# A change to a kernel

A Trainium2 kernel in raw Bass. Each change is traced through the code before it is run; then its result is given, and at the end why.

## The inputs

From the reference program:

~~~python
kernel_name = 'mk_perceiver_d1_seqx_r2_7116a6'
~~~

The reference program's inputs, by name, type and shape:

~~~text
x: float32 [1, 512, 512]
ctx_1024: float32 [1, 8192, 512]
L0_xattn_gamma_x: float32 [512]
L0_xattn_beta_x: float32 [512]
L0_xattn_gamma_l: float32 [512]
L0_xattn_beta_l: float32 [512]
L0_xattn_Wq: float32 [512, 512]
L0_xattn_Wkv: float32 [512, 1024]
L0_xattn_Wo: float32 [512, 512]
L0_attn_Wq: float32 [8, 512, 512]
L0_attn_bq: float32 [8, 512]
L0_attn_Wk: float32 [8, 512, 512]
L0_attn_bk: float32 [8, 512]
L0_attn_Wv: float32 [8, 512, 512]
L0_attn_bv: float32 [8, 512]
L0_attn_Wo: float32 [8, 512, 512]
L0_attn_bo: float32 [8, 512]
L0_attn_ln1_s: float32 [8, 512]
L0_attn_ln1_b: float32 [8, 512]
L0_attn_Wf1: float32 [8, 512, 2048]
L0_attn_bf1: float32 [8, 2048]
L0_attn_Wf2: float32 [8, 2048, 512]
L0_attn_bf2: float32 [8, 512]
L0_attn_ln2_s: float32 [8, 512]
L0_attn_ln2_b: float32 [8, 512]
L0_ffn_controller: float32 [512, 16, 4]
L0_ffn_f1: float32 [512, 16, 4, 64]
L0_ffn_f2: float32 [16, 4, 64, 512]
L0_ffn_bias: float32 [16, 4, 64]
~~~

## The kernel

This version passes the check below. Parts that the changes do not touch are left out, as marked.

~~~python
from contextlib import ExitStack
import numpy as np
import concourse.bass as bass
from concourse import mybir
F32 = mybir.dt.float32
F16 = mybir.dt.float16
BF16 = mybir.dt.bfloat16
ALU = mybir.AluOpType
ACT = mybir.ActivationFunctionType
AX_X = mybir.AxisListType.X
P = 128
TOK = 512
D = 512
TT = TOK // P
CH = D // P
HD = 64
PAIRS = D // (2 * HD)
CTX = 8192
BLK = 512
CTX_BLOCKS = CTX // BLK
KB = CTX_BLOCKS + TOK // BLK
SUB = BLK // P
BLOCKS = PAIRS * KB
EPS_OUTER = 1e-5
EPS_XATTN = 1e-5
# ... lines 26 to 36 left out
def km_rows(pair):
    return [(slice(HD * e + 32 * half, HD * e + 32 * half + 32), (slice(HD * pair + 32 * e, HD * pair + 32 * e + 32), half))
            for e in range(2) for half in range(2)]
# ... lines 40 to 46 left out
def product3(pe, out, lhs, rhs, first, last, **kw):
    (lh, ll), (rh, rl) = lhs, rhs
    pe.matmul(out, lh, rh, start=first, stop=False, **kw)
    pe.matmul(out, lh, rl, start=False, stop=False, **kw)
    return pe.matmul(out, ll, rh, start=False, stop=last, **kw)
def latents_phase(k):
    nc = k.nc
    sems = []
    with ExitStack() as ctx:
        def sb(name, shape, dt):
            return ctx.enter_context(nc.sbuf_tensor(name, shape, dt))
        def sem(name):
            sems.append(nc.alloc_semaphore(name))
            return sems[-1]
        wkv = slots(k.wt_hi, 4, 4, F32, 2 * D)
        wkv_g = slots(k.wt_hi, 8, 4, F32, 2 * D)
        wkv_hi = slots(k.wt_lo, 4, 2, F16, 2 * D)
        wkv_lo = slots(k.wt_lo, 2, 2, BF16, 2 * D)
        wq, z = (rows(k.h_lo, 8 * n, 8).rearrange("p (c n) -> p c n", n=D) for n in range(2))
        lat_t = slots(k.wt_lo, 6, 2, F32, D)
        raw, xn = [k.stage[:, u] for u in range(2)], k.stage[:, 2]
# ... lines 68 to 84 stand in the diff
        tp_ready, lat_done, lat_hi_done, lat_lo_done = (sem(n) for n in (
            "tp_ready", "lat_done", "lat_hi_done", "lat_lo_done"))
        w_hi_done, w_lo_done, w_scaled, wg_hi_done, wg_lo_done, beta_done = (sem(n) for n in (
# ... lines 88 to 104 stand in the diff
                for rows, tile in km_rows(0):
                    sp.dma_start(k.km[1][rows, :], kt_hi[tile[0], tile[1], :]).then_inc(km_in, 16)
                for g in range(PAIRS):
                    sp.dma_start(k.k_store(0, CTX_BLOCKS, g), kt_hi[:, g, :]).then_inc(stored, 16)
                sp.wait_ge(lo_copied, 2 * PAIRS + PAIRS)
# ... lines 110 to 119 stand in the diff
                g.memset(k.ident[:], 0.0).then_inc(zeroed, 1)
                g.memset(k.ident16[:], 0.0).then_inc(zeroed, 1)
                g.memset(k.neg_half[:], -0.5).then_inc(consts, 1)
                g.memset(k.ones[:], 1.0).then_inc(consts, 1)
                pool.wait_ge(zeroed, 2)
                for m in (k.ident, k.ident16):
# ... lines 126 to 174 stand in the diff
                    for s in range(2):
                        rows = slice(HD * s, HD * (s + 1))
                        v.scalar_tensor_tensor(out=k.q_lo[0:HD, 2 * p + s, :], in0=mm[p % 4][rows, :],
                                               scalar=HD ** -0.5, in1=k.q_hi[rows, 2 * p + s, :],
                                               op0=ALU.mult, op1=ALU.subtract).then_inc(lo_copied, 1)
                for p in range(PAIRS):
# ... lines 181 to 211 stand in the diff
                        for half in range(2):
                            a.activation(k.q_hi[HD * half:HD * (half + 1), 2 * p + s, :],
                                         mm[p % 4][HD * s:HD * (s + 1), :], ACT.Copy,
                                         scale=HD ** -0.5).then_inc(hi_copied, 1)
                for p in range(PAIRS):
                    act.wait_ge(mm_ready, PAIRS + p + 1)
                    a.activation(kt_hi[:, p, :], mm[p % 4][:], ACT.Copy).then_inc(hi_copied, 1)
                    act.wait_ge(w_scaled, p + 1)
                    a.activation(k.wg_hi[:, p, :], wkv_g[:, p, :], ACT.Copy).then_inc(wg_hi_done, 1)
# ... lines 221 to 246 stand in the diff
                        cols = slice(p * P, (p + 1) * P)
# ... lines 248 to 260 stand in the diff
                    else:
                        pe.wait_ge(bias_copied, t - 1)
                    for c in range(CH):
                        rows = slice(t * P, (t + 1) * P)
# ... lines 265 to 276 stand in the diff
        def sb(name, shape, dt):
            return ctx.enter_context(nc.sbuf_tensor(name, shape, dt))
        def sem(name):
            return ctx.enter_context(nc.semaphore(name))
        def pb(name, shape, dt):
            return ctx.enter_context(nc.psum_tensor(name, shape, dt))
# ... lines 283 to 292 stand in the diff
        tp = [pb(f"c_tp{n}", [P, BLK], F32) for n in range(2)]
        pj = [pb(f"c_pj{n}", [P, BLK], F32) for n in range(4)]
        mx = pb("c_mx", [P, 2, BLK], F32)
        maxima = k.pmax[:].rearrange("p (s q) b -> p s (q b)", s=2)
        raw_in = [sem(f"c_raw_in{u}") for u in range(2)]
        tab_in = [sem(f"c_tab_in{u}") for u in range(2)]
        km_in = [sem(f"c_km_in{u}") for u in range(4)]
        stored = k.stored
        stats_done, mv_done, var_done, rstd_done, norm_done = (sem(n) for n in (
            "c_stats_done", "c_mv_done", "c_var_done", "c_rstd_done", "c_norm_done"))
        tp_ready, xt_hi_done, xt_lo_done = (sem(n) for n in ("c_tp_ready", "xt_hi_done", "xt_lo_done"))
        k_ready, k_mult, k_added, k_hi_done, k_lo_done = (sem(n) for n in (
            "k_ready", "k_mult", "k_added", "k_hi_done", "k_lo_done"))
        v_ready, v_copied = sem("v_ready"), sem("c_v_copied")
        mx_ready, mx_done = sem("c_mx_ready"), sem("c_mx_done")
        passed = sem("c_passed")
        units, w_in, w_hi, w_lo = (nc.alloc_semaphore(n) for n in ("c_units", "c_w_in", "c_w_hi", "c_w_lo"))
        k.spare_semaphores += [units, w_in, w_hi, w_lo]
        hi_pieces, lo_pieces = (w[:].rearrange("p a c n -> p (a c) n") for w in (k.wt_hi, k.wt_lo))
        ctx_v = k.ctx.rearrange("(b t p) d -> b p t d", p=P, t=SUB)
        tab_v = k.rope.rearrange("p s (b n) -> b p s n", n=BLK)
        HALF_BLOCKS = CTX_BLOCKS // 2
        STORES = 16 * (2 * PAIRS + 1)
        k.stores = STORES * HALF_BLOCKS
        KM_IN = 16 * len(km_rows(0))
# ... lines 318 to 325 left out
        def is_first(i):
            return isinstance(i, int) and i == 0
# ... lines 328 to 344 left out
        with nc.Block() as block:
            @block.sync
            def _(sp):
                def load_raw(i, u):
                    sp.dma_start(raw[u], ctx_v[2 * i + u]).then_inc(raw_in[u], 16)
                def load_tab(i, u):
                    sp.dma_start(tab[u][:], tab_v[2 * i + u]).then_inc(tab_in[u], 16)
                def load_km(slot, u, pair):
                    for rows_, (part, m) in km_rows(pair):
                        sp.dma_start(km[slot][rows_, :], kt[u][part, 0, m, :]).then_inc(km_in[slot], 16)
                def store_keys(i, u, hl, tile):
                    sp.dma_start(k.k_store(hl, 2 * i + u, tile), kt[u][:, hl, tile, :]).then_inc(stored[u], 16)
# ... lines 357 to 359 left out
                def body(i, u):
                    b = 2 * i + u
                    sp.wait_ge(k_hi_done, 4 * b + 2)
                    sp.sem_inc(passed, 1)
                    if not is_zero(b):
                        sp.wait_ge(mx_ready, earlier_units(b))
                        sp.sem_inc(passed, 1)
# ... lines 367 to 369 left out
                    for hl, done in enumerate((k_hi_done, k_lo_done)):
                        if hl:
                            sp.wait_ge(done, 4 * b + 2)
                            sp.sem_inc(passed, 1)
                        for tile in range(2):
                            store_keys(i, u, hl, tile)
                    for hl, done in enumerate((k_hi_done, k_lo_done)):
                        sp.wait_ge(done, 4 * b + 4)
                        sp.sem_inc(passed, 1)
                        for tile in range(2, 4):
                            store_keys(i, u, hl, tile)
                    if not before_end(i, u, 1):
                        sp.wait_ge(w_lo, 4 * EARLY_CHUNKS)
                        for n in range(2):
                            sp.wait_ge(stored[n], STORES * (HALF_BLOCKS - 1))
                            k.load_k(sp, 0, n, n)
                    if before_end(i, u, 2):
                        sp.wait_ge(k_mult, 8 * b + 8)
                        sp.sem_inc(passed, 1)
                        load_tab(*after(i, u, 2))
                    if before_end(i, u, 3):
                        sp.wait_ge(norm_done, SUB * b + SUB)
                        sp.sem_inc(passed, 1)
                        load_raw(*after(i, u, 3))
                    sp.wait_ge(v_copied, SUB * b + SUB)
                    sp.sem_inc(passed, 1)
                    sp.dma_start(k.v_store(b), vo[u]).then_inc(stored[u], 16)
# ... lines 397 to 402 stand in the diff
                for u in range(2):
                    sp.wait_ge(km_in[u], KM_IN * HALF_BLOCKS)
                    sp.wait_ge(km_in[2 + u], KM_IN)
            @block.gpsimd
            def _(pool):
                g = nc.gpsimd
# ... lines 409 to 415 stand in the diff
                        pool.wait_ge(k_mult, 8 * b + 4 * n + 3)
                        g.tensor_tensor(a_cos[n], a_cos[n], b_sin[n], ALU.subtract).then_inc(k_added, 1)
                        pool.wait_ge(k_mult, 8 * b + 4 * n + 4)
                        g.tensor_tensor(b_cos[n], b_cos[n], a_sin[n], ALU.add).then_inc(k_added, 1)
                    def key_low(n):
                        for m, turned in enumerate((a_cos[n], b_cos[n])):
                            tile = 2 * n + m
                            pool.wait_ge(k_hi_done, 4 * b + tile + 1)
                            if not is_first(i) and tile == 0:
                                pool.wait_ge(stored[u], STORES * i)
                            g.tensor_tensor(kt[u][:, 1, tile, :], turned, kt[u][:, 0, tile, :],
                                            ALU.subtract).then_inc(k_lo_done, 1)
# ... lines 428 to 430 left out
                    if before_end(i, u, 2):
                        rstd_of(b + 2)
                    if has_pieces(i, u):
                        for n in range(4):
                            pool.wait_ge(w_hi, 4 * i + n - 3)
                            g.tensor_tensor(lo_pieces[:, piece_at(i, n), :], k.res[:, n:n + 1, :],
                                            hi_pieces[:, piece_at(i, n), :], ALU.subtract).then_inc(w_lo, 1)
                over_blocks(pool, body)
            @block.vector
            def _(dve):
                v = nc.vector
                def norm_stats(i, u):
                    b = 2 * i + u
                    if not (is_first(i) and u == 1):
                        dve.wait_ge(raw_in[u], 16 * i)
                    if not (is_first(i) and u == 1):
                        dve.wait_ge(norm_done, SUB * (b - 1))
                    for t in range(SUB):
                        v.bn_stats(stats[:, t, :], raw[u][:, t, :]).then_inc(stats_done, 1)
                    dve.wait_ge(stats_done, SUB * b)
                    dve.sem_inc(passed, 1)
                    for t in range(SUB):
                        v.bn_aggr(mv[:, t, :], stats[:, t, :]).then_inc(mv_done, 1)
                    dve.wait_ge(mv_done, SUB * b)
                    v.tensor_scalar(var_eps[:], mv[:, :, 1], EPS_XATTN, None, ALU.add).then_inc(var_done, 1)
                def normalise(i, u):
                    b = 2 * i + u
                    dve.wait_ge(rstd_done, b)
                    dve.wait_ge(tp_ready, CH * b)
                    for t in range(SUB):
                        v.tensor_scalar(xn[:, t, :], raw[u][:, t, :], mv[:, t, 0:1], rstd[:, t:t + 1],
                                        ALU.subtract, ALU.mult).then_inc(norm_done, 1)
                def low(i, u, c):
                    b = 2 * i + u
                    dve.wait_ge(xt_hi_done, CH * b + c + 1)
                    v.tensor_tensor(xt_lo[u][:, c, :], tp[c % 2][:], xt_hi[u][:, c, :],
                                    ALU.subtract).then_inc(xt_lo_done, 1)
                def products(i, u, tile):
# ... lines 469 to 476 left out
                    for out, trig in (first, second):
                        v.scalar_tensor_tensor(out=out, in0=pj[tile][:], scalar=k.bias_cols[:, tile:tile + 1],
                                               in1=tab[u][:, trig, :], op0=ALU.add, op1=ALU.mult).then_inc(k_mult, 1)
                def unit_max(index, at):
                    dve.wait_ge(mx_ready, index + 1)
# ... lines 482 to 490 stand in the diff
                        normalise(*after(i, u, 1))
                    if isinstance(i, int) and (i, u) == (HALF_BLOCKS - 1, 1):
                        dve.wait_ge(w_lo, 4 * EARLY_CHUNKS)
# ... lines 494 to 499 left out
                    for tile in range(TT):
                        products(i, u, tile)
                        unit_max(earlier_units(b) + tile, column(tile, CTX_BLOCKS if is_zero(b) else b - 1))
                    if before_end(i, u, 1):
                        low(*after(i, u, 1), 0)
                        low(*after(i, u, 1), 1)
                    late_max(0)
                    if before_end(i, u, 2):
                        norm_stats(*after(i, u, 2))
                    late_max(1)
                    if before_end(i, u, 1):
                        low(*after(i, u, 1), 2)
                    late_max(2)
                    if before_end(i, u, 1):
                        low(*after(i, u, 1), 3)
# ... lines 515 to 517 left out
            def _(act):
                a = nc.scalar
                def high(i, u, c):
                    b = 2 * i + u
                    act.wait_ge(tp_ready, CH * b + c + 1)
# ... lines 523 to 528 stand in the diff
                        act.wait_ge(km_in[2 + u], KM_IN)
                    a.activation(kt[u][:, 0, tile, :], (a_cos, b_cos)[tile % 2][tile // 2], ACT.Copy).then_inc(k_hi_done, 1)
                def values(i, u, t):
                    act.wait_ge(v_ready, SUB * (2 * i + u) + t + 1)
                    if not is_first(i) and t == 0:
# ... lines 534 to 541 stand in the diff
                    key_high(i, u, 0)
                    key_high(i, u, 1)
                    values(i, u, 0)
                    key_high(i, u, 2)
                    if more:
                        high(*nxt, 0)
                        high(*nxt, 1)
                    key_high(i, u, 3)
                    values(i, u, 1)
                    if more:
                        high(*nxt, 2)
                    values(i, u, 2)
                    if more:
                        high(*nxt, 3)
                    values(i, u, 3)
                    if has_pieces(i, u):
                        act.wait_ge(w_in, 16 * i)
                        for n in range(4):
                            a.activation(hi_pieces[:, piece_at(i, n), :], k.res[:, n:n + 1, :], ACT.Copy).then_inc(w_hi, 1)
                over_blocks(act, body)
            @block.tensor
            def _(pe):
                t_ = nc.tensor
                def transposes(i, u, c):
                    b = 2 * i + u
                    if not (is_first(i) and u == 0):
                        pe.wait_ge(norm_done, SUB * b)
                    if not (is_first(i) and u == 0 and c < 2):
                        pe.wait_ge(xt_lo_done, CH * b + c - 1)
                    for t in range(SUB):
                        m = t_.transpose(tp[c % 2][:, t * P:(t + 1) * P], xn[:, t, c * P:(c + 1) * P], k.ident[:])
                    m.then_inc(tp_ready, 1)
                def keys(i, u, tile):
                    b = 2 * i + u
                    pe.wait_ge(xt_lo_done, CH * b + CH)
                    if not is_zero(b):
                        pe.wait_ge(v_copied, SUB * (b - 1) + tile + 1)
                    cols = slice(tile * P, (tile + 1) * P)
                    for c in range(CH):
                        m = product3(t_, pj[tile][:], (k.wg_hi[:, c, cols], k.wg_lo[:, c, cols]),
                                     (xt_hi[u][:, c, :], xt_lo[u][:, c, :]), c == 0, c == CH - 1)
                    m.then_inc(k_ready, 1)
                def values(i, u, t):
                    pe.wait_ge(k_mult, 8 * (2 * i + u) + 2 * t + 2)
                    rows_ = slice(t * P, (t + 1) * P)
                    for c in range(CH):
                        m = product3(t_, pj[t][:], (xt_hi[u][:, c, rows_], xt_lo[u][:, c, rows_]),
                                     (k.wg_hi[:, c, D:], k.wg_lo[:, c, D:]), c == 0, c == CH - 1)
                    m.then_inc(v_ready, 1)
                def unit_max(index, pair, slot, j, loads):
                    if loads is not None:
                        pe.wait_ge(km_in[slot], KM_IN * loads)
                    if not (isinstance(index, int) and index == 0):
                        pe.wait_ge(mx_done, index)
                    for s in range(2):
                        part = slice(s * HD, (s + 1) * HD)
# ... lines 598 to 605 stand in the diff
                    nxt = after(i, u, 1)
                    late = late_pair(i, u)
                    def late_unit(j):
                        if late:
# ... lines 610 to 633 left out
def attention_phase(k):
# ... lines 635 to 640 left out
    with ExitStack() as ctx:
        def sb(name, shape, dt):
            return ctx.enter_context(nc.sbuf_tensor(name, shape, dt))
        def sem(name):
            return ctx.enter_context(nc.semaphore(name))
# ... lines 646 to 683 left out
        with nc.Block() as block:
            @block.sync
            def _(sp):
# ... lines 687 to 695 left out
                def block_done(p, b, n):
                    g = p * KB + b
                    at, to = two_on(p, b)
                    if at < PAIRS:
                        sp.wait_ge(scores_ready, SUB * (g + 1))
                        sp.sem_inc(passed, 1)
                        k.load_k(sp, at, to, n)
                    q, x = max_block(at, to)
                    if q < PAIRS:
                        sp.wait_ge(mx_ready, TT * (g + 1))
                        sp.sem_inc(passed, 1)
                        load_m(q, x, n)
                    if at < PAIRS:
                        sp.wait_ge(pv_done, P_BUFS + SUB * (g + 1))
                        sp.sem_inc(passed, 1)
# ... lines 711 to 715 left out
                for u in range(2):
                    sp.wait_ge(k.stored[u], k.stores)
# ... lines 718 to 731 left out
            def _(pool):
                g = nc.gpsimd
                pool.sem_inc(pool_summed, P_BUFS)
# ... lines 735 to 750 left out
            def _(dve):
# ... lines 752 to 773 left out
                def weight_low(p, b):
# ... lines 775 to 777 left out
                    v.tensor_tensor(lo_pieces[:, at, :], staged_pieces[:, bass.ds(n, 1), :],
                                    hi_pieces[:, at, :], ALU.subtract).then_inc(w_lo, 1)
# ... lines 780 to 896 left out
            def _(pe):
                t_ = nc.tensor
# ... lines 899 to 1020 left out
def layers_phase(k):
    nc = k.nc
    with ExitStack() as ctx:
        def sb(name, shape, dt):
            return ctx.enter_context(nc.sbuf_tensor(name, shape, dt))
        def sem(name):
            return ctx.enter_context(nc.semaphore(name))
# ... lines 1028 to 1031 left out
        xt_hi, xt_lo = k.xt_hi, k.xt_lo
# ... lines 1033 to 1042 left out
        res = k.res
# ... lines 1044 to 1050 left out
        stats = sb("l_stats", [P, TT, 6], F32)
        mv = sb("l_mv", [P, TT, 2], F32)
        var_eps = sb("l_var_eps", [P, TT], F32)
        rstd = sb("l_rstd", [P, TT], F32)
# ... lines 1055 to 1060 left out
        mm = [k.scores[n // 2][:, n % 2 * D:(n % 2 + 1) * D] for n in range(4)]
        tok = [pb(f"l_tok{n}", [P, D], F32) for n in range(2)]
        tp = [pb(f"l_tp{n}", [P, CH, P], F32) for n in range(2)]
# ... lines 1064 to 1068 left out
        vec_in, zeroed, cols_ready, cols_done, cur_done = (sem(n) for n in (
# ... lines 1070 to 1079 left out
        stats_done, mv_done, var_done, rstd_done, scaled, normed = (sem(n) for n in (
            "l_stats_done", "l_mv_done", "l_var_done", "l_rstd_done", "l_scaled", "normed"))
        tp_ready, xt_hi_done, xt_lo_done = (sem(n) for n in ("l_tp_ready", "l_xt_hi_done", "l_xt_lo_done"))
# ... lines 1083 to 1110 left out
        with nc.Block() as block:
# ... lines 1112 to 1177 left out
            def _(dve):
# ... lines 1179 to 1183 left out
                def low(m, t):
                    dve.wait_ge(xt_hi_done, m + 1)
                    v.tensor_tensor(xt_lo[:, :, t * P:(t + 1) * P], tp[t % 2][:], xt_hi[:, :, t * P:(t + 1) * P],
                                    ALU.subtract).then_inc(xt_lo_done, 1)
# ... lines 1188 to 1241 left out
                def row_low(t):
                    dve.wait_ge(row_hi_done, t + 1)
                    v.tensor_tensor(k.f_lo[:, t, :], res[:, t, :], k.f_hi[:, t, :], ALU.subtract).then_inc(row_lo_done, 1)
# ... lines 1245 to 1386 left out
            def _(act):
# ... lines 1388 to 1390 left out
                def high(m, t):
                    act.wait_ge(tp_ready, m + 1)
                    a.activation(xt_hi[:, :, t * P:(t + 1) * P], tp[t % 2][:], ACT.Copy).then_inc(xt_hi_done, 1)
# ... lines 1394 to 1499 left out
            def _(pe):
                t_ = nc.tensor
                def transposes(m, t, event=None):
                    pe.wait_ge(normed, (m if event is None else event) + 1)
                    if not (isinstance(m, int) and m < 2):
                        pe.wait_ge(xt_lo_done, m - 1)
                    for c in range(CH):
                        x = t_.transpose(tp[t % 2][:, c, :], res[:, t, c * P:(c + 1) * P], k.ident[:])
                    x.then_inc(tp_ready, 1)
# ... lines 1509 to 1603 left out
QUADS = EX * GROUPS // P
C_GROUP, C_HALF, C_TIE, C_COLS = 0, 8, 72, 88
def expert_phase(k):
# ... lines 1607 to 1610 left out
    with ExitStack() as ctx:
        def sb(name, shape, dt):
            return ctx.enter_context(nc.sbuf_tensor(name, shape, dt))
        def sem(name):
            return ctx.enter_context(nc.semaphore(name))
# ... lines 1616 to 1623 left out
        f_hi, f_lo = k.f_hi, k.f_lo
        ft_hi, ft_lo = k.xt_hi, k.xt_lo
        stats = sb("e_stats", [P, 6], F32)
        mv = sb("e_mv", [P, 2], F32)
        var_eps = sb("e_var_eps", [P, 1], F32)
        rstd = sb("e_rstd", [P, 1], F32)
# ... lines 1630 to 1638 left out
        inner = [k.stage[:, 2, n].rearrange("p (a n) -> p a n", a=8) for n in range(2)]
# ... lines 1640 to 1651 left out
        stats_done, mv_done, var_done, rstd_done, normed = (sem(n) for n in (
# ... lines 1653 to 1655 left out
        fr_hi_done, fr_lo_done, tp_ready, ft_hi_done, ft_lo_done = (sem(n) for n in (
# ... lines 1657 to 1662 left out
        back_ready, back_done, inter_ready, it_hi_done, it_lo_done, out_ready, out_added, stored = (sem(n) for n in (
# ... lines 1664 to 1670 left out
        with nc.Block() as block:
# ... lines 1672 to 1779 left out
            def _(act):
# ... lines 1781 to 1792 left out
                def back_copy(n):
# ... lines 1794 to 1796 left out
                    dst = back_early if n < QUADS // 4 else back_late
# ... lines 1798 to 1823 left out
                for q in range(QUADS):
# ... lines 1825 to 1827 left out
                    a.activation(it_hi[q % 2], work[q % 2][:], ACT.Copy).then_inc(it_hi_done, 1)
# ... lines 1829 to 1831 left out
            def _(pe):
                t_ = nc.tensor
# ... lines 1834 to 1844 left out
                def select(t):
# ... lines 1846 to 1848 left out
                    for c in range(CH):
# ... lines 1850 to 1855 left out
                        t_.matmul(out, f_lo[:, t, c * P:(c + 1) * P], rhs, start=False, stop=True).then_inc(sel_ready, 1)
# ... lines 1857 to 1869 left out
                t_.transpose(bias_bank[:, 0:EP], k.bias_rows[:], k.ident[0:EP, 0:EP]).then_inc(bias_ready, 1)
# ... lines 1871 to 1875 left out
                x.then_inc(tp_ready, 1)
# ... lines 1877 to 1933 left out
def perceiver_kernel(nc, args, out):
# ... lines 1935 to 1942 left out
    k.wq, k.wkv, k.xwo = args["L0_xattn_Wq"], args["L0_xattn_Wkv"], args["L0_xattn_Wo"]
# ... lines 1944 to 1957 left out
    k.v_store = lambda b: values_v[b]
# ... lines 1959 to 1965 left out
    with ExitStack() as ctx:
        def sb(name, shape, dt):
            return ctx.enter_context(nc.sbuf_tensor(name, shape, dt))
        k.x_sb = sb("x_sb", [P, TT, D], F32)
        k.ident = sb("ident", [P, P], F32)
        k.ident16 = sb("ident16", [P, P], F16)
        k.ones = sb("ones", [P, P], F32)
        k.neg_half = sb("neg_half", [P, 16], F32)
        k.res = sb("res", [P, TT, D], F32)
        k.wt_hi = sb("wt_hi", [P, CHUNKS, 4, D], F16)
        k.wt_lo = sb("wt_lo", [P, CHUNKS, 4, D], BF16)
        k.stage = sb("stage", [P, STAGES, 4, D], F32)
        k.xt_hi, k.f_hi = (sb(n, [P, CH, TOK], F16) for n in ("xt_hi", "f_hi"))
        k.xt_lo, k.f_lo = (sb(n, [P, CH, TOK], BF16) for n in ("xt_lo", "f_lo"))
# ... lines 1980 to 1983 left out
        with nc.sbuf_tensor("h_lo", [P, FT, TOK], BF16) as k.h_lo, ExitStack() as banks, ExitStack() as xattn:
            def xsb(name, shape, dt):
                return xattn.enter_context(nc.sbuf_tensor(name, shape, dt))
            k.o_hi, k.o_lo = k.h_lo[:, 0:PAIRS].bitcast(F16), k.h_lo[:, PAIRS:2 * PAIRS]
            k.q_hi = xsb("q_hi", [P, 2 * PAIRS, TOK], F16)
            k.q_lo = xsb("q_lo", [HD + 1, 2 * PAIRS, TOK], F16)
            k.wg_hi, k.wg_lo = slots(k.wt_hi, 0, 2, F16, 2 * D), slots(k.wt_lo, 0, 2, BF16, 2 * D)
            k.kt = [k.wt_hi[:, 4 - 2 * u:6 - 2 * u] for u in range(2)]
            k.bias_cols = xsb("kv_bias_cols", [P, 2 * CH], F32)
            k.ka = [k.res[:, n].bitcast(F16).rearrange("p (s n) -> p s n", s=2) for n in range(2)]
            k.kh = [k.res[:, 2 + n].bitcast(F16).rearrange("p (s n) -> p s n", s=2) for n in range(2)]
# ... lines 1995 to 2000 stand in the diff
            context_phase(k)
            k.scores = [banks.enter_context(nc.psum_tensor(f"scores{n}", [P, 2 * TOK], F32)) for n in range(2)]
            attention_phase(k)
# ... lines 2004 to 2046 left out
~~~

## The check

Each version is built for the chip and then run in the instruction-level simulator with its race detector on. The run must end, and the outputs must be finite and agree with the reference within bounds. A version can fail by a data race, a semaphore race, a deadlock, NaN or inf, wrong values, a read of memory that it has not written, or a refusal by the build. The simulator fills memory that was never written with NaN and refuses most reads of bytes that still belong to an earlier tile.

## Change 1, to the kernel above

~~~diff
--- before.py
+++ after.py
@@ -68,17 +68,23 @@
         wq_hi, wq_lo = k.f_hi, k.f_lo
         vecs = sb("vecs", [P, 4, CH], F32)
         beta_cols = sb("beta_cols", [P, CH, P], F32)
+        beta_hi = sb("beta_hi", [P, CH, P], F16)
+        beta_lo = sb("beta_lo", [P, CH, P], BF16)
         stats = sb("stats", [P, TT, 6], F32)
         mv = sb("mv", [P, TT, 2], F32)
         var_eps = sb("var_eps", [P, TT], F32)
         rstd = sb("rstd", [P, TT], F32)
+        var_out = sb("var_out", [P, TT], F32)
+        rstd_in = sb("rstd_in", [P, TT], F32)
         lat_hi, lat_lo = k.xt_hi, k.xt_lo
         kt_hi, kt_lo = k.kt[1][:, 0], k.kt[1][:, 1]
-        v_out = sb("v_out", [P, PAIRS, SUB, P], F32)
+        v_out = k.res[:].rearrange("p t d -> p (t d)").rearrange("p (a t d) -> p a t d", a=PAIRS, t=SUB)
         tp = [ctx.enter_context(nc.psum_tensor(f"tp{i}", [P, TOK], F32)) for i in range(2)]
         mm = [ctx.enter_context(nc.psum_tensor(f"mm{i}", [P, 512], F32)) for i in range(4)]
+        lat_bank = [tp[0][:], tp[1][:], mm[2][:], mm[3][:]]
         x_in = [sem(f"x_in{t}") for t in range(TT)]
-        w_in, vec_in, raw_in = sem("w_in"), sem("vec_in"), sem("raw_in")
+        wq_in, wkv_in, vec_in, raw_in = sem("wq_in"), sem("wkv_in"), sem("vec_in"), sem("raw_in")
+        inner, wq_lo_done = sem("inner"), sem("wq_lo_done")
         zeroed, consts = sem("zeroed"), sem("consts")
         stats_done, mv_done, var_done, rstd_done, norm_done = (sem(n) for n in (
             "stats_done", "mv_done", "var_done", "rstd_done", "norm_done"))
@@ -88,17 +94,17 @@
             "w_hi_done", "w_lo_done", "w_scaled", "wg_hi_done", "wg_lo_done", "beta_done"))
         mm_ready, hi_copied, lo_copied, v_copied, stored = (sem(n) for n in (
             "mm_ready", "hi_copied", "lo_copied", "v_copied", "stored"))
-        bias_copied, turned, cols_copied, km_in = (sem(n) for n in ("bias_copied", "bias_turned", "cols_copied", "km_in"))
+        bias_copied, km_in = sem("bias_copied"), sem("km_in")
         with nc.Block() as block:
             @block.sync
             def _(sp):
                 for t in range(TT):
                     sp.dma_start(k.x_sb[:, t, :], k.x[t * P:(t + 1) * P, :]).then_inc(x_in[t], 16)
+                sp.dma_start(wq, k.wq.rearrange("(c p) n -> p c n", p=P)).then_inc(wq_in, 16)
                 for n, v in enumerate((k.gamma_x, k.beta_x, k.gamma_l, k.beta_l)):
                     sp.dma_start(vecs[:, n, :], v.rearrange("(c p) -> p c", p=P),
                                  allow_slow_non_contiguous=True).then_inc(vec_in, 16)
-                sp.dma_start(wq, k.wq.rearrange("(c p) n -> p c n", p=P)).then_inc(w_in, 16)
-                sp.dma_start(wkv, k.wkv.rearrange("(c p) n -> p c n", p=P)).then_inc(w_in, 16)
+                sp.dma_start(wkv, k.wkv.rearrange("(c p) n -> p c n", p=P)).then_inc(wkv_in, 16)
                 for b in range(2):
                     sp.dma_start(raw[b], k.ctx.rearrange("(b t p) d -> b p t d", p=P, t=SUB)[b]).then_inc(raw_in, 16)
                 sp.wait_ge(hi_copied, 4 * PAIRS + PAIRS)
@@ -110,10 +116,7 @@
                 for g in range(PAIRS):
                     sp.dma_start(k.k_store(1, CTX_BLOCKS, g), kt_lo[:, g, :]).then_inc(stored, 16)
                 sp.wait_ge(v_copied, TT)
-                sp.dma_start(k.v_store(CTX_BLOCKS), v_out[:]).then_inc(stored, 16)
-                sp.wait_ge(km_in, 16 * len(km_rows(0)))
-                sp.wait_ge(stored, 16 * (2 * PAIRS + 1))
-                sp.wait_ge(raw_in, 32)
+                sp.dma_start(k.v_store(CTX_BLOCKS), v_out).then_inc(stored, 16)
             @block.gpsimd
             def _(pool):
                 g = nc.gpsimd
@@ -126,49 +129,70 @@
                     g.affine_select(out=m[:], in_=m[:], compare_op=ALU.not_equal, fill=1.0, base=0,
                                     pattern=[[-1, P]], channel_multiplier=1).then_inc(consts, 1)
                 pool.wait_ge(consts, 4)
-                for n in range(3):
-                    pool.wait_ge(var_done, n + 1)
-                    g.tensor_tensor(rstd[:], var_eps[:], k.neg_half[:, 0:TT], ALU.pow).then_inc(rstd_done, 1)
+                pool.wait_ge(var_done, 1)
+                g.tensor_tensor(rstd_in[:], var_eps[:], k.neg_half[:, 0:TT], ALU.pow).then_inc(rstd_done, 1)
+                pool.wait_ge(inner, 3)
+                g.tensor_tensor(rstd[:], var_out[:], k.neg_half[:, 0:TT], ALU.pow).then_inc(rstd_done, 1)
+                pool.wait_ge(wq_in, 16)
+                for c in range(CH):
+                    pool.wait_ge(w_hi_done, c + 1)
+                    g.tensor_tensor(wq_lo[:, c, :], wq[:, c, :], wq_hi[:, c, :], ALU.subtract).then_inc(wq_lo_done, 1)
+                for c in range(CH):
+                    pool.wait_ge(wg_hi_done, c + 1)
+                    g.tensor_tensor(k.wg_lo[:, c, :], wkv_g[:, c, :], k.wg_hi[:, c, :],
+                                    ALU.subtract).then_inc(wg_lo_done, 1)
+                    if c == 1:
+                        pool.wait_ge(var_done, 2)
+                        g.tensor_tensor(rstd[:], var_eps[:], k.neg_half[:, 0:TT], ALU.pow).then_inc(rstd_done, 1)
+                pool.wait_ge(var_done, 3)
+                g.tensor_tensor(k.c_rstd[:], k.c_var_eps[:], k.neg_half[:, 0:SUB], ALU.pow).then_inc(rstd_done, 1)
             @block.vector
             def _(dve):
                 v = nc.vector
-                def norm(n, src, dst, eps):
-                    for t in range(TT):
-                        if n == 0:
-                            dve.wait_ge(x_in[t], 16)
-                        if n == 1:
-                            dve.wait_ge(norm_done, t + 1)
-                        v.bn_stats(stats[:, t, :], src[:, t, :]).then_inc(stats_done, 1)
-                    dve.wait_ge(stats_done, TT * (n + 1))
-                    for t in range(TT):
-                        v.bn_aggr(mv[:, t, :], stats[:, t, :]).then_inc(mv_done, 1)
-                    dve.wait_ge(mv_done, TT * (n + 1))
-                    v.tensor_scalar(var_eps[:], mv[:, :, 1], eps, None, ALU.add).then_inc(var_done, 1)
-                    dve.wait_ge(rstd_done, n + 1)
-                    for t in range(TT):
-                        v.tensor_scalar(dst[:, t, :], src[:, t, :], mv[:, t, 0:1], rstd[:, t:t + 1],
-                                        ALU.subtract, ALU.mult).then_inc(norm_done, 1)
-                norm(0, k.x_sb, z, EPS_OUTER)
-                norm(1, z, z, EPS_XATTN)
-                dve.wait_ge(w_in, 32)
-                dve.wait_ge(w_hi_done, 1)
-                v.tensor_tensor(wq_lo[:], wq, wq_hi[:], ALU.subtract).then_inc(w_lo_done, 1)
+                for t in range(TT):
+                    dve.wait_ge(x_in[t], 16)
+                    v.bn_stats(stats[:, t, :], k.x_sb[:, t, :]).then_inc(stats_done, 1)
+                dve.wait_ge(stats_done, TT)
+                for t in range(TT):
+                    v.bn_aggr(mv[:, t, :], stats[:, t, :]).then_inc(mv_done, 1)
+                dve.wait_ge(mv_done, TT)
+                v.tensor_scalar(var_eps[:], mv[:, :, 1], EPS_OUTER, None, ALU.add).then_inc(var_done, 1)
+                dve.wait_ge(rstd_done, 1)
+                v.tensor_tensor(var_out[:], rstd_in[:], rstd_in[:], ALU.mult).then_inc(inner, 1)
+                dve.wait_ge(inner, 1)
+                v.tensor_tensor(var_out[:], var_out[:], mv[:, :, 1], ALU.mult).then_inc(inner, 1)
+                dve.wait_ge(inner, 2)
+                v.tensor_scalar(var_out[:], var_out[:], EPS_XATTN, None, ALU.add).then_inc(inner, 1)
+                dve.wait_ge(rstd_done, 2)
+                v.tensor_tensor(rstd_in[:], rstd_in[:], rstd[:], ALU.mult).then_inc(inner, 1)
+                dve.wait_ge(inner, 4)
+                for t in range(TT):
+                    v.tensor_scalar(z[:, t, :], k.x_sb[:, t, :], mv[:, t, 0:1], rstd_in[:, t:t + 1],
+                                    ALU.subtract, ALU.mult).then_inc(norm_done, 1)
                 dve.wait_ge(vec_in, 64)
                 for c in range(CH):
                     dve.wait_ge(tp_ready, c + 1)
-                    v.tensor_scalar(lat_t[:, c, :], tp[c % 2][:], vecs[:, 2, c:c + 1], vecs[:, 3, c:c + 1],
+                    v.tensor_scalar(lat_t[:, c, :], lat_bank[c], vecs[:, 2, c:c + 1], vecs[:, 3, c:c + 1],
                                     ALU.mult, ALU.add).then_inc(lat_done, 1)
+                    if c:
+                        dve.wait_ge(lat_hi_done, c)
+                        v.tensor_tensor(lat_lo[:, c - 1, :], lat_t[:, c - 1, :], lat_hi[:, c - 1, :],
+                                        ALU.subtract).then_inc(lat_lo_done, 1)
+                dve.wait_ge(lat_hi_done, CH)
+                v.tensor_tensor(lat_lo[:, CH - 1, :], lat_t[:, CH - 1, :], lat_hi[:, CH - 1, :],
+                                ALU.subtract).then_inc(lat_lo_done, 1)
                 for c in range(CH):
-                    dve.wait_ge(lat_hi_done, c + 1)
-                    v.tensor_tensor(lat_lo[:, c, :], lat_t[:, c, :], lat_hi[:, c, :],
-                                    ALU.subtract).then_inc(lat_lo_done, 1)
-                dve.wait_ge(w_hi_done, 2)
-                v.tensor_tensor(wkv_lo, wkv, wkv_hi, ALU.subtract).then_inc(w_lo_done, 1)
+                    v.tensor_scalar(beta_cols[:, c, :], k.ones[:], vecs[:, 1, c:c + 1], None,
+                                    ALU.mult).then_inc(beta_done, 1)
+                dve.wait_ge(wkv_in, 16)
+                for c in range(CH):
+                    dve.wait_ge(w_hi_done, CH + c + 1)
+                    v.tensor_tensor(wkv_lo[:, c, :], wkv[:, c, :], wkv_hi[:, c, :], ALU.subtract).then_inc(w_lo_done, 1)
+                dve.wait_ge(w_hi_done, 2 * CH + 1)
+                v.tensor_tensor(beta_lo[:], beta_cols[:], beta_hi[:], ALU.subtract).then_inc(w_lo_done, 1)
                 for c in range(CH):
                     v.tensor_scalar(wkv_g[:, c, :], wkv[:, c, :], vecs[:, 0, c:c + 1], None,
                                     ALU.mult).then_inc(w_scaled, 1)
-                    v.tensor_scalar(beta_cols[:, c, :], k.ones[:], vecs[:, 1, c:c + 1], None,
-                                    ALU.mult).then_inc(beta_done, 1)
                 for p in range(PAIRS):
                     dve.wait_ge(mm_ready, p + 1)
                     dve.wait_ge(hi_copied, 4 * (p + 1))
@@ -181,31 +205,60 @@
                     dve.wait_ge(hi_copied, 4 * PAIRS + p + 1)
                     v.tensor_tensor(kt_lo[:, p, :], mm[p % 4][:], kt_hi[:, p, :],
                                     ALU.subtract).then_inc(lo_copied, 1)
-                for c in range(CH):
-                    dve.wait_ge(wg_hi_done, c + 1)
-                    v.tensor_tensor(k.wg_lo[:, c, :], wkv_g[:, c, :], k.wg_hi[:, c, :],
-                                    ALU.subtract).then_inc(wg_lo_done, 1)
                 dve.wait_ge(raw_in, 32)
-                norm(2, raw[0], xn, EPS_XATTN)
-                dve.wait_ge(bias_copied, 2)
                 for t in range(TT):
+                    v.bn_stats(stats[:, t, :], raw[0][:, t, :]).then_inc(stats_done, 1)
+                dve.wait_ge(stats_done, 2 * TT)
+                for t in range(TT):
+                    v.bn_aggr(mv[:, t, :], stats[:, t, :]).then_inc(mv_done, 1)
+                dve.wait_ge(mv_done, 2 * TT)
+                v.tensor_scalar(var_eps[:], mv[:, :, 1], EPS_XATTN, None, ALU.add).then_inc(var_done, 1)
+                def value(t):
                     dve.wait_ge(mm_ready, 2 * PAIRS + 2 + t + 1)
                     v.tensor_tensor(v_out[:, :, t, :], mm[(t + 2) % 4][:].rearrange("p (a d) -> p a d", a=PAIRS),
                                     k.kv_bias[:, D:2 * D].rearrange("p (a d) -> p a d", a=PAIRS),
                                     ALU.subtract).then_inc(v_copied, 1)
-                dve.wait_ge(turned, 1)
+                def row_low(c):
+                    dve.wait_ge(lat_hi_done, CH + c + 1)
+                    v.tensor_tensor(k.f_lo[:, c, :], tp[c % 2][:], k.f_hi[:, c, :], ALU.subtract).then_inc(lat_lo_done, 1)
+                dve.wait_ge(rstd_done, 3)
+                for t in range(TT):
+                    v.tensor_scalar(xn[:, t, :], raw[0][:, t, :], mv[:, t, 0:1], rstd[:, t:t + 1],
+                                    ALU.subtract, ALU.mult).then_inc(norm_done, 1)
+                for t in range(TT):
+                    v.bn_stats(stats[:, t, :], raw[1][:, t, :]).then_inc(stats_done, 1)
+                dve.wait_ge(stats_done, 3 * TT)
+                for t in range(TT):
+                    v.bn_aggr(k.c_mv[:, t, :], stats[:, t, :]).then_inc(mv_done, 1)
+                dve.wait_ge(mv_done, 3 * TT)
+                v.tensor_scalar(k.c_var_eps[:], k.c_mv[:, :, 1], EPS_XATTN, None, ALU.add).then_inc(var_done, 1)
+                dve.wait_ge(bias_copied, 2)
+                value(0)
+                row_low(0)
+                value(1)
+                row_low(1)
+                value(2)
+                row_low(2)
+                row_low(3)
+                dve.wait_ge(mm_ready, 2 * PAIRS + 2 + TT + 1)
                 for n in range(2):
                     v.tensor_copy(k.bias_cols[:, n * CH:(n + 1) * CH],
-                                  tp[n][:].rearrange("p (c n) -> p c n", n=P)[:, :, 0]).then_inc(cols_copied, 1)
+                                  mm[2 + n][:].rearrange("p (c n) -> p c n", n=P)[:, :, 0]).then_inc(w_scaled, 1)
+                value(3)
             @block.scalar
             def _(act):
                 a = nc.scalar
-                act.wait_ge(w_in, 32)
-                a.activation(wq_hi[:], wq, ACT.Copy).then_inc(w_hi_done, 1)
-                a.activation(wkv_hi, wkv, ACT.Copy).then_inc(w_hi_done, 1)
+                act.wait_ge(wq_in, 16)
+                for c in range(CH):
+                    a.activation(wq_hi[:, c, :], wq[:, c, :], ACT.Copy).then_inc(w_hi_done, 1)
                 for c in range(CH):
                     act.wait_ge(lat_done, c + 1)
                     a.activation(lat_hi[:, c, :], lat_t[:, c, :], ACT.Copy).then_inc(lat_hi_done, 1)
+                act.wait_ge(wkv_in, 16)
+                for c in range(CH):
+                    a.activation(wkv_hi[:, c, :], wkv[:, c, :], ACT.Copy).then_inc(w_hi_done, 1)
+                act.wait_ge(beta_done, CH)
+                a.activation(beta_hi[:], beta_cols[:], ACT.Copy).then_inc(w_hi_done, 1)
                 for p in range(PAIRS):
                     act.wait_ge(mm_ready, p + 1)
                     for s in range(2):
@@ -221,26 +274,27 @@
                 for n in range(2):
                     act.wait_ge(mm_ready, 2 * PAIRS + n + 1)
                     a.activation(k.kv_bias[:, n * D:(n + 1) * D], mm[n][:], ACT.Copy).then_inc(bias_copied, 1)
+                for c in range(CH):
+                    act.wait_ge(tp_ready, CH + c + 1)
+                    a.activation(k.f_hi[:, c, :], tp[c % 2][:], ACT.Copy).then_inc(lat_hi_done, 1)
             @block.tensor
             def _(pe):
                 t_ = nc.tensor
                 pe.wait_ge(consts, 4)
-                pe.wait_ge(norm_done, 2 * TT)
+                pe.wait_ge(norm_done, TT)
                 for c in range(CH):
-                    if c >= 2:
-                        pe.wait_ge(lat_done, c - 1)
                     for t in range(TT):
-                        m = t_.transpose(tp[c % 2][:, t * P:(t + 1) * P], z[:, t, c * P:(c + 1) * P], k.ident[:])
+                        m = t_.transpose(lat_bank[c][:, t * P:(t + 1) * P], z[:, t, c * P:(c + 1) * P], k.ident[:])
                     m.then_inc(tp_ready, 1)
                 pe.wait_ge(lat_lo_done, CH)
-                pe.wait_ge(w_lo_done, 1)
+                pe.wait_ge(wq_lo_done, CH)
                 for p in range(PAIRS):
                     for c in range(CH):
                         cols = slice(p * P, (p + 1) * P)
                         m = product3(t_, mm[p % 4][:], (wq_hi[:, c, cols], wq_lo[:, c, cols]),
                                      (lat_hi[:, c, :], lat_lo[:, c, :]), c == 0, c == CH - 1)
                     m.then_inc(mm_ready, 1)
-                pe.wait_ge(w_lo_done, 2)
+                pe.wait_ge(w_lo_done, CH)
                 for p in range(PAIRS):
                     pe.wait_ge(lo_copied, 2 * (p + 1))
                     for c in range(CH):
@@ -248,13 +302,20 @@
                         m = product3(t_, mm[p % 4][:], (wkv_hi[:, c, cols], wkv_lo[:, c, cols]),
                                      (lat_hi[:, c, :], lat_lo[:, c, :]), c == 0, c == CH - 1)
                     m.then_inc(mm_ready, 1)
-                pe.wait_ge(beta_done, CH)
+                pe.wait_ge(w_lo_done, CH + 1)
                 for n in range(2):
                     pe.wait_ge(lo_copied, 2 * PAIRS + n + 1)
                     for c in range(CH):
-                        m = t_.matmul(mm[n][:], beta_cols[:, c, :], wkv[:, c, n * D:(n + 1) * D],
-                                      start=c == 0, stop=c == CH - 1)
+                        m = product3(t_, mm[n][:], (beta_hi[:, c, :], beta_lo[:, c, :]),
+                                     (wkv_hi[:, c, n * D:(n + 1) * D], wkv_lo[:, c, n * D:(n + 1) * D]),
+                                     c == 0, c == CH - 1)
                     m.then_inc(mm_ready, 1)
+                def row_transposes(c):
+                    if c >= 2:
+                        pe.wait_ge(lat_lo_done, CH + c - 1)
+                    for t in range(SUB):
+                        m = t_.transpose(tp[c % 2][:, t * P:(t + 1) * P], xn[:, t, c * P:(c + 1) * P], k.ident[:])
+                    m.then_inc(tp_ready, 1)
                 for t in range(TT):
                     if t < 2:
                         pe.wait_ge(lo_copied, 2 * PAIRS + t + 3)
@@ -265,12 +326,21 @@
                         m = product3(t_, mm[(t + 2) % 4][:], (lat_hi[:, c, rows], lat_lo[:, c, rows]),
                                      (wkv_hi[:, c, D:], wkv_lo[:, c, D:]), c == 0, c == CH - 1)
                     m.then_inc(mm_ready, 1)
+                    if t == 0:
+                        pe.wait_ge(norm_done, 2 * TT)
+                    if t < 2:
+                        row_transposes(t)
+                    if t == 2:
+                        row_transposes(2)
+                        row_transposes(3)
+                pe.wait_ge(v_copied, 2)
                 for n in range(2):
                     for c in range(CH):
-                        m = t_.transpose(tp[n][:, c * P:(c + 1) * P], k.kv_bias[:, (n * CH + c) * P:(n * CH + c + 1) * P],
+                        m = t_.transpose(mm[2 + n][:, c * P:(c + 1) * P], k.kv_bias[:, (n * CH + c) * P:(n * CH + c + 1) * P],
                                          k.ident[:])
-                m.then_inc(turned, 1)
+                m.then_inc(mm_ready, 1)
     k.spare_semaphores = sems
+    k.lat_km, k.lat_stored = km_in, stored
 def context_phase(k):
     nc = k.nc
     with ExitStack() as ctx:
@@ -283,10 +353,8 @@
         raw, xn = [k.stage[:, u] for u in range(2)], k.stage[:, 2]
         tab = [sb(f"tab{u}", [P, 2, BLK], F32) for u in range(2)]
         stats = sb("c_stats", [P, SUB, 6], F32)
-        mv = sb("c_mv", [P, SUB, 2], F32)
-        var_eps = sb("c_var_eps", [P, SUB], F32)
-        rstd = sb("c_rstd", [P, SUB], F32)
-        xt_hi, xt_lo = [k.xt_hi, k.f_hi], [k.xt_lo, k.f_lo]
+        mv, var_eps, rstd = k.c_mv, k.c_var_eps, k.c_rstd
+        xt_hi, xt_lo = [k.f_hi, k.xt_hi], [k.f_lo, k.xt_lo]
         a_cos, a_sin, b_cos, b_sin = ([rows(k.h_lo, 8 * n + 2 * m, 2) for n in range(2)] for m in range(4))
         kt, km = k.kt, k.km
         vo = [slots(k.wt_lo, 2 + 2 * u, 2, F32, D).rearrange("p a (t d) -> p a t d", d=P) for u in range(2)]
@@ -397,6 +465,8 @@
                     if u == 0 and 1 <= i <= EARLY_CHUNKS:
                         if i > 1:
                             sp.wait_ge(w_lo, 4 * (i - 1))
+                        else:
+                            sp.wait_ge(k.lat_stored, 16 * (2 * PAIRS + 1))
                         sp.dma_start(k.res[:], k.first_weights(STAGES - 1 + i).rearrange("(c p) n -> p c n", p=P)).then_inc(w_in, 16)
                 for b in range(CTX_BLOCKS):
                     body(b // 2, b % 2)
@@ -409,7 +479,7 @@
                 def rstd_of(b):
                     pool.wait_ge(var_done, b)
                     g.tensor_tensor(rstd[:], var_eps[:], k.neg_half[:, 0:SUB], ALU.pow).then_inc(rstd_done, 1)
-                rstd_of(1)
+                pool.sem_inc(rstd_done, 1)
                 def body(i, u):
                     b = 2 * i + u
                     def turn(n):
@@ -482,9 +552,10 @@
                     v.tensor_reduce(maxima[:, :, at], mx[:], AX_X, ALU.max).then_inc(mx_done, 1)
                 def column(j, at):
                     return bass.ds(j * MAX_COLS + at, 1)
-                for c in range(CH):
-                    low(0, 0, c)
-                norm_stats(0, 1)
+                dve.sem_inc(xt_lo_done, CH)
+                dve.sem_inc(stats_done, SUB)
+                dve.sem_inc(mv_done, SUB)
+                dve.sem_inc(var_done, 1)
                 def body(i, u):
                     b = 2 * i + u
                     if before_end(i, u, 1):
@@ -523,6 +594,8 @@
                     a.activation(xt_hi[u][:, c, :], tp[c % 2][:], ACT.Copy).then_inc(xt_hi_done, 1)
                 def key_high(i, u, tile):
                     act.wait_ge(k_added, 4 * (2 * i + u) + tile + 1)
+                    if is_first(i) and u == 1 and tile == 0:
+                        act.wait_ge(k.lat_stored, 16 * (2 * PAIRS + 1))
                     if not is_first(i) and tile == 0:
                         act.wait_ge(stored[u], STORES * i)
                         act.wait_ge(km_in[u], KM_IN * i)
@@ -534,8 +607,7 @@
                         act.wait_ge(stored[u], STORES * i)
                     a.activation(vo[u][:, :, t, :], pj[t][:].rearrange("p (a d) -> p a d", a=PAIRS),
                                  ACT.Copy).then_inc(v_copied, 1)
-                for c in range(CH):
-                    high(0, 0, c)
+                act.sem_inc(xt_hi_done, CH)
                 def body(i, u):
                     more = before_end(i, u, 1)
                     nxt = after(i, u, 1)
@@ -598,8 +670,8 @@
                         m = t_.matmul(mx[:, s, :], k.q_hi[part, 2 * pair + s, j * P:(j + 1) * P], km[slot][part, :],
                                       start=True, stop=True)
                     m.then_inc(mx_ready, 1)
-                for c in range(CH):
-                    transposes(0, 0, c)
+                pe.sem_inc(tp_ready, CH)
+                pe.wait_ge(k.lat_km, 16 * len(km_rows(0)))
                 def body(i, u):
                     b = 2 * i + u
                     more = before_end(i, u, 1)
@@ -1995,6 +2067,9 @@
             k.stored = [xattn.enter_context(nc.semaphore(f"c_stored{n}")) for n in range(2)]
             k.k_loaded = [xattn.enter_context(nc.semaphore(f"k_loaded{n}")) for n in range(2)]
             k.km = [xsb(f"km{n}", [P, BLK], F16) for n in range(4)]
+            k.c_mv = xsb("c_mv", [P, SUB, 2], F32)
+            k.c_var_eps = xsb("c_var_eps", [P, SUB], F32)
+            k.c_rstd = xsb("c_rstd", [P, SUB], F32)
             k.pmax = xsb("pmax", [P, UNITS, MAX_COLS], F32)
             k.kv_bias = slots(k.wt_lo, 8, 1, F32, 2 * D)[:, 0]
             latents_phase(k)
~~~

### Trace

1. Diff inventory.
- Latents buffers: `beta_hi`, `beta_lo`, `var_out` and `rstd_in` are new; `v_out` becomes a view of `k.res`; `lat_bank` covers tp0, tp1, mm2, mm3.
- Latents semaphores: `w_in` splits into `wq_in` and `wkv_in`; `inner` and `wq_lo_done` are new; `turned` and `cols_copied` go.
- SP: DMA order changes and three final waits go.
- Pool: takes the wq_lo and wg_lo subtractions and computes four rstd values.
- DVE: fused double norm, reordered splits, block 0 rows and block 1 statistics.
- ACT: per-chunk copies, `beta_hi`, and `k.f_hi` rows.
- PE: row transposes, three-product bias, bias turned into mm2 and mm3.
- Context: shared `c_mv`, `c_var_eps`, `c_rstd`; swapped xt lists; prologues replaced by `sem_inc`; waits on `lat_stored` and `lat_km`.

2. Fused norm. DVE waits `mv_done` 4 and writes `var_eps`; Pool waits `var_done` 1 and raises `rstd_done` to 1. DVE then raises `inner` to 1, 2, 3 with a wait between each. Pool waits `inner` 3 and raises `rstd_done` to 2; DVE waits 2, multiplies, and waits `inner` 4. The scale is r1·(var·r1²+eps)^-½, and the first norm's mean is zero. This equals the two norms.

3. Are `mv`, `rstd` and `var_eps` rewritten too early? The second `bn_aggr` into `mv` comes after DVE waited `tp_ready`, which PE raises after `norm_done` 4, so the z reads are over. Pool's second write of `rstd` waits `var_done` 2, raised after DVE passed `inner` 4. `var_eps` is rewritten after `rstd_done` 1. The raw[1] statistics rewrite `stats` after `mv_done` 8. Each is ordered.

4. Weight counts. ACT raises `w_hi_done` to 4 (wq), 8 (wkv), 9 (beta). Pool's wq_lo waits c+1, giving 1 to 4. DVE's wkv_lo waits 5 to 8 and beta_lo waits 9. ACT's beta copy needs `beta_done` 4, which DVE raises before its wkv waits, so no cycle forms. `w_lo_done` goes 4 then 5; PE waits 4 before keys and 5 before bias. `k.ones` comes from Pool, and DVE has passed `tp_ready`, which follows `consts` 4.

5. Latent transposes in mm2 and mm3: can the q matmul of p=2 overwrite unread data? PE waits `lat_lo_done` 4. The last lat_lo follows `lat_hi_done` 4, which follows `lat_done` 4, so all four banks have been read. The loop for c=1..3 waits `lat_hi_done` c and uses chunk c-1, which matches.

6. Tail schedule, tried for deadlock. Pool's third rstd stands behind wg_lo c=0,1, needing `wg_hi_done` 2, which needs key matmuls p=0,1 and `w_scaled` 2; none depends on it. PE t=0 gives `mm_ready` 11, then waits `norm_done` 8, supplied after `rstd_done` 3. Row 0 gives `tp_ready` 5, ACT gives `lat_hi_done` 5. DVE value(0) needs 11, and row_low(0) gives `lat_lo_done` 5. PE t=1 gives 12 and row 1; t=2 gives 13, then row 2 waits `lat_lo_done` 5 and row 3 waits 6. DVE reaches row_low(1) after value(1), needing only 12. PE t=3 gives 14 and waits `v_copied` 2, already met. The turned bias gives 15, DVE copies it, then value(3) makes `v_copied` 4. No cycle.

7. PSUM in this tail. Rows reuse tp0 and tp1 after the `lat_lo_done` waits, which imply ACT's read too. t=2 and t=3 reuse mm0 and mm1 after `bias_copied` 1 and 2. The bias turn writes mm2 and mm3 after value(0) and value(1). DVE reads them after 15. The Trainium skill's PSUM page forbids two engines in one bank × quadrant at once; these waits keep them apart.

8. `k.f_hi`/`k.f_lo` held wq_hi/wq_lo. The first row write follows `tp_ready` 5, after all q matmuls; the skill's TensorE page says matmuls complete in program order. Pool's reads of wq_hi end before `wq_lo_done` 4, which PE waited for. Context takes `xt_hi[0]` as `k.f_hi`, which matches, and block 1 writes the latents' former `k.xt_hi`.

9. The removed final waits leave DMAs in flight at the phase boundary. `raw_in` is still waited at 32 by DVE. The others read `kt[1]` and `k.res`, which outlive the latents stack, and write `km[1]` and DRAM. `v_out` is 4·4·128 floats, exactly one partition of `k.res`.
- `k.res`: its first context write is the i=1 weight DMA, behind `lat_stored` 144. The stores are 4+4+1=9 times 16, equal to 144.
- `kt[1]` high: ACT waits `lat_stored` 144 at block 1, tile 0.
- The km copies also read it, on another semaphore. PE waits `lat_km` 64 (four pieces) before any unit; ACT's write follows `k_added`, `k_mult` and `k_ready` of block 1, so it is after them.
- `kt[1]` low: Pool waits `k_hi_done` 5, raised past ACT's wait.
- `km[1]`: PE's first read is behind `lat_km`, and SP's reloads wait `k_hi_done` or `mx_ready`, both downstream.
- DRAM keys and values of the latents: SP has seen 144 before its attention loads.

10. Context seeds. Formerly the prologue left `tp_ready` 4, `xt_hi_done` 4, `xt_lo_done` 4, `stats_done` 4, `mv_done` 4, `var_done` 1, `rstd_done` 1. The `sem_inc` calls give the same. Each comes from the engine that later increments that semaphore and stands first in its stream. normalise(0,1) waits `rstd_done` 1 and `tp_ready` 4, then reads `c_mv` and `c_rstd`, written in latents under those objects. PE's transposes(0,1,c) wait `norm_done` 4 and `xt_lo_done` 3,4,5,6; DVE's low order supplies 5 and 6. One `passed` increment disappears with norm_stats(0,1); no printed line waits on `passed`.

11. Is `w_scaled` reused wrongly? It goes 4 to 6 at the end, and ACT waits at most 4. `bias_cols` is read in later phases only, across the block boundary. PE reads `kv_bias` after `bias_copied` 2 at t=3.

12. Space and operands. Latents lose 8192 bytes and gain about 2 KiB. Three tiny tensors now live through attention. Pool touches SBUF only. The mixed F16/BF16 product has the operand types of the other product3 calls. The handling of `spare_semaphores` is left out; the printed lines clear nothing early.

13. Forecast: no fault found. The riskiest new access is the `kt[1]` overwrite at block 1 while the latents' stores and km copies may be in flight; `act.wait_ge(k.lat_stored, 16 * (2 * PAIRS + 1))` and PE's `lat_km` wait close it. The remaining doubt lies in the omitted lines, so a pass is expected.

Verdict before the run: it passes the check (chance of passing: 82 in 100).

### Result

The version passed the check. It also gave the right result on a Trainium2 chip.

## Why change 1 passed

A near version failed with a semaphore race:

~~~text
SemaphoreRace: DVE (I-172) increments semaphore 137:w_lo_done from 4 to 5 and is not ordered after PE (I-349)'s wait for it >= 4, which can be met by Pool (I-100) (incremented it to 1), Pool (I-102) (incremented it to 2), Pool (I-104) (incremented it to 3), Pool (I-106) (incremented it to 4) and also by Pool (I-100) (incremented it to 1), Pool (I-102) (incremented it to 2), Pool (I-104) (incremented it to 3) and this update: on hardware the wait may pass after either.
~~~

From that version to this one (the hunks that bear on the fault; 13 others are left out):

~~~diff
--- before.py
+++ after.py
@@ -85,9 +85,5 @@
         x_in = [sem(f"x_in{t}") for t in range(TT)]
         wq_in, wkv_in, vec_in, raw_in = sem("wq_in"), sem("wkv_in"), sem("vec_in"), sem("raw_in")
-        scaled_var, inner_var, rstd_both, beta_hi_done, beta_lo_done = (sem(n) for n in (
-            "scaled_var", "inner_var", "rstd_both", "beta_hi_done", "beta_lo_done"))
-        raw_stats, raw_mv, xn_ready, xn_hi_done, xn_lo_done = (sem(n) for n in (
-            "raw_stats", "raw_mv", "xn_ready", "xn_hi_done", "xn_lo_done"))
-        next_var, next_rstd = sem("next_var"), sem("next_rstd")
+        inner, wq_lo_done = sem("inner"), sem("wq_lo_done")
         zeroed, consts = sem("zeroed"), sem("consts")
         stats_done, mv_done, var_done, rstd_done, norm_done = (sem(n) for n in (
@@ -136,10 +132,10 @@
                 pool.wait_ge(var_done, 1)
                 g.tensor_tensor(rstd_in[:], var_eps[:], k.neg_half[:, 0:TT], ALU.pow).then_inc(rstd_done, 1)
-                pool.wait_ge(inner_var, 1)
+                pool.wait_ge(inner, 3)
                 g.tensor_tensor(rstd[:], var_out[:], k.neg_half[:, 0:TT], ALU.pow).then_inc(rstd_done, 1)
                 pool.wait_ge(wq_in, 16)
                 for c in range(CH):
                     pool.wait_ge(w_hi_done, c + 1)
-                    g.tensor_tensor(wq_lo[:, c, :], wq[:, c, :], wq_hi[:, c, :], ALU.subtract).then_inc(w_lo_done, 1)
+                    g.tensor_tensor(wq_lo[:, c, :], wq[:, c, :], wq_hi[:, c, :], ALU.subtract).then_inc(wq_lo_done, 1)
                 for c in range(CH):
                     pool.wait_ge(wg_hi_done, c + 1)
@@ -292,5 +288,5 @@
                     m.then_inc(tp_ready, 1)
                 pe.wait_ge(lat_lo_done, CH)
-                pe.wait_ge(w_lo_done, CH)
+                pe.wait_ge(wq_lo_done, CH)
                 for p in range(PAIRS):
                     for c in range(CH):
@@ -299,5 +295,5 @@
                                      (lat_hi[:, c, :], lat_lo[:, c, :]), c == 0, c == CH - 1)
                     m.then_inc(mm_ready, 1)
-                pe.wait_ge(w_lo_done, 2 * CH)
+                pe.wait_ge(w_lo_done, CH)
                 for p in range(PAIRS):
                     pe.wait_ge(lo_copied, 2 * (p + 1))
~~~

The place where it could most easily have broken is the count that guards the low halves of the weights. Here each of the two semaphores concerned has one incrementing engine. Pool's four `wq_lo` subtractions raise `wq_lo_done`, and PE waits `pe.wait_ge(wq_lo_done, CH)` before the q products. DVE's four `wkv_lo` subtractions and its `beta_lo` raise `w_lo_done`, which PE awaits at 4 and then 5.

In the near version Pool's `wq_lo` also raised `w_lo_done`, and PE waited for `CH` and then `2 * CH`. DVE's first `wkv_lo` waits for `wkv_in` and a `w_hi_done` count from ACT, and nothing printed makes it wait for Pool's `wq_lo` subtractions. So Pool's 1, 2, 3 plus one DVE increment also make 4. The message says exactly this: DVE (I-172) takes it from 4 to 5 and is not ordered after PE (I-349)'s wait for >= 4. PE could then read `wq_lo` before chunk 3 was written (on the chip not run).

The deciding rule comes from the message: a wait must not be reachable by a different set of increments. The other merged counters keep one engine each: `inner`, `stats_done`, `mv_done`, `var_done`, `lat_lo_done` and `w_scaled` on DVE, `rstd_done` on Pool, `w_hi_done` and `lat_hi_done` on ACT, `tp_ready` and `mm_ready` on PE.

The trace in hindsight. The forecast was right.

Step 4 decided it. Recounted, `w_hi_done` reaches 4, 8 and 9, `wq_lo_done` reaches 4, and `w_lo_done` reaches 4 and then 5. It did not ask which engines raise `w_lo_done`, the very point where the near version failed. Steps 3, 6 and 10 recount correctly, including `mm_ready` 11 to 15 and `xt_lo_done` 3 to 6. Step 9's 144 and 64 are right.

Step 12 left the handling of `spare_semaphores` open because those lines are left out, and step 9's attention loads are only partly printed. The simulator and chip runs showed no fault from either.

To carry over. When work is moved to another engine and semaphores are merged or reused, list for each awaited semaphore every engine that increments it; if there are two, check that the later increments are ordered after the wait for the lower count or after the increments which that wait counts.
